# A change to a kernel

A Trainium2 kernel in raw Bass. Each change is traced through the code before it is run; then its result is given, and at the end why.

## The inputs

From the reference program:

~~~python
kernel_name = 'mk_decoder_postln_d2_seqx_r8_9d69ae'
~~~

The reference program's inputs, by name, type and shape:

~~~text
x: float32 [8, 256, 128]
ctx_768: float32 [8, 1601, 96]
mask_BxS2_bk0: bool [8, 1601]
L0_attn_Wq: float32 [128, 128]
L0_attn_Wk: float32 [128, 128]
L0_attn_Wv: float32 [128, 128]
L0_attn_Wo: float32 [128, 128]
L0_xattn_Wq: float32 [128, 128]
L0_xattn_bq: float32 [128]
L0_xattn_Wk: float32 [96, 128]
L0_xattn_bk: float32 [128]
L0_xattn_Wv: float32 [96, 128]
L0_xattn_bv: float32 [128]
L0_ffn_gate_w: float32 [32, 128]
L0_ffn_gate_bias: float32 [32]
L0_ffn_w_gate: float32 [32, 64, 128]
L0_ffn_w_up: float32 [32, 64, 128]
L0_ffn_w_down: float32 [32, 128, 64]
L0_ffn_sh_gate: float32 [128, 128]
L0_ffn_sh_up: float32 [128, 128]
L0_ffn_sh_down: float32 [128, 128]
L1_attn_W_q: float32 [128, 128]
L1_attn_b_q: float32 [128]
L1_attn_W_k: float32 [128, 128]
L1_attn_b_k: float32 [128]
L1_attn_W_v: float32 [128, 128]
L1_attn_b_v: float32 [128]
L1_attn_W_o: float32 [128, 128]
L1_attn_b_o: float32 [128]
L1_attn_rel_k_table: float32 [5, 8]
L1_attn_rel_v_table: float32 [5, 8]
L1_xattn_Wq: float32 [768, 128]
L1_xattn_bq: float32 [768]
L1_xattn_Wk: float32 [768, 96]
L1_xattn_bk: float32 [768]
L1_xattn_Wv: float32 [768, 96]
L1_xattn_bv: float32 [768]
L1_xattn_Wo: float32 [128, 768]
L1_xattn_bo: float32 [128]
L1_ffn_gate_W: float32 [8, 128]
L1_ffn_expert_W: float32 [8, 128, 128]
L1_ffn_out_W: float32 [128, 128]
~~~

## The kernel

This version passes the check below. Parts that the changes do not touch are left out, as marked.

~~~python
from contextlib import ExitStack
import concourse.bass as bass
from concourse import mybir
F32 = mybir.dt.float32
F16 = mybir.dt.float16
BF16 = mybir.dt.bfloat16
I32 = mybir.dt.int32
U8 = mybir.dt.uint8
ALU = mybir.AluOpType
ACT = mybir.ActivationFunctionType
AX = mybir.AxisListType
P = 128
NB, SEQ, D = 8, 256, 128
QT = SEQ // P
CTX, DC = 1601, 96
NK = (CTX + P - 1) // P
# ... lines 17 to 19 left out
XH, XD = 12, 64
KE = DC + 3
SHIFT = DC
NE, EI = 32, 64
EC = NE * EI // P
# ... lines 25 to 28 left out
CHUNKS = [(0, 401), (401, 400), (801, 400), (1201, 400)]
NPAIR = (NK + 1) // 2
class Count:
    def __init__(self, sem, per):
        self.sem, self.per = sem, per
    def at(self, b, n):
        assert 1 <= n <= self.per, (n, self.per)
        return b.n * self.per + n
class Batch:
    def __init__(self, n, odd):
        self.n, self.odd = n, odd
    def plus(self, k):
        return Batch(self.n + k, (self.odd + k) % 2)
    def known(self, *which):
        return isinstance(self.n, int) and self.n in which
    def next_head(self, h):
        if h < XH:
            return self, h
        return (None, None) if self.known(NB - 1) else (self.plus(1), h - XH)
# ... lines 48 to 64 left out
def counted(pieces, n):
    taken = 0
    for p in pieces:
        taken += 1
        yield
# ... lines 70 to 77 stand in the diff
LANES = P // SLOT
SHIFT_UNIT = 16.0
def key_block(g):
# ... lines 81 to 87 left out
def decoder_kernel(nc, d, out, dve_steps):
    ctx = ExitStack()
    with ctx:
        def sb(name, shape, dt=F32):
            return ctx.enter_context(nc.sbuf_tensor(name, shape, dt))
        def count(name, per=1):
            return Count(ctx.enter_context(nc.semaphore(name)), per)
# ... lines 95 to 99 left out
        xq_h = sb("xq_h", [KE, XH, SEQ], F16)
# ... lines 101 to 124 left out
        before = const("before")
# ... lines 126 to 159 left out
        ident16 = sb("ident16", [P, P], F16)
# ... lines 161 to 172 left out
        a_mat = sb("a_mat", [P, 1 + XH, KE])
        a_c = sb("a_c", [KE, 1 + XH])
        g_mat = sb("g_mat", [DC + 1, 1 + XH, D + 1])
# ... lines 176 to 184 left out
                self.xt = sb("xt" + c, [P, 1 + SEQ])
# ... lines 186 to 190 left out
                self.xmax = sb("xmax" + c, [P, QT, 4])
                self.xneg = sb("xneg" + c, [P, QT], F16)
                self.xo = sb("xo" + c, [DC + 1, SEQ])
                self.xr = sb("xr" + c, [P, QT])
        front, cross = Side("_f"), Side("_x")
# ... lines 196 to 216 left out
        contexts = [Context(), Context()]
# ... lines 218 to 247 left out
        ps = ctx.enter_context(nc.psum_tensor("ps", [P, 8, 512], F32))
        def bank(i, rows=P, c0=0, n=512):
            return ps[0:rows, i, c0:c0 + n]
# ... lines 251 to 270 left out
        folded = ctx.enter_context(nc.semaphore("folded"))
# ... lines 272 to 279 left out
        xt_ready = [count(f"xt_ready{n}") for n in range(6)]
# ... lines 281 to 312 left out
        tok_lo = count("tok_lo")
        def heads_(name, per):
            return [count(f"{name}0", per), count(f"{name}1", per * XH)]
# ... lines 316 to 323 stand in the diff
        xa_s = heads_("xa_s", NPAIR)
        xa_e = heads_("xa_e", NPAIR)
        xa_l = heads_("xa_l", NPAIR)
        xa_pv = heads_("xa_pv", 1)
        xa_o = heads_("xa_o", 1)
        xa_f = heads_("xa_f", 1)
        xa_a = heads_("xa_a", 1)
# ... lines 331 to 350 left out
        def run(eng, sublayer, begin=lambda part, i=None: None):
# ... lines 352 to 366 left out
            with eng.Fori(2, NB, 2) as i:
                begin(2, i)
                for odd in range(2):
# ... lines 370 to 373 left out
                    fronts(b, stream, PIECES[4] - IN_X0, 5, 2, 3)
            begin(3)
            stream = chain(part(6, last.plus(-1)), part(4, last))
            for _ in range(PIECES[6] + IN_X0):
                next(stream)
            fronts(last.plus(1), stream, PIECES[4] - IN_X0, 5)
# ... lines 380 to 394 stand in the diff
        def _(sp):
            for t, src in first_loads:
                sp.dma_start(t, src).then_inc(loaded_first, 16)
# ... lines 398 to 402 left out
            def load_context(b):
                if not b.known(0):
                    sp.wait_ge(c_lo.sem, c_lo.at(b.plus(-1), 1))
                    sp.wait_ge(c_ext.sem, c_ext.at(b.plus(-1), 1))
                sp.dma_start(ct32[0:DC, :], d["ctxT"][at_(b)].rearrange("a c k -> (a c) k")).then_inc(ct_in.sem, 16)
                sp.dma_start(mrow_u8[DC + 2:DC + 3, :], d["mask"][at_(b), :]).then_inc(ct_in.sem, 16)
            def load_tokens(b):
                if not b.known(0):
                    sp.wait_ge(tok_lo.sem, tok_lo.at(b.plus(-1), 1))
# ... lines 412 to 441 left out
            sp.wait_ge(x_out.sem, 16 * NB + 16)
        @block.tensor
        def _(pe):
# ... lines 445 to 447 left out
            def folding(_):
# ... lines 449 to 452 left out
                for h in range(1 + XH):
# ... lines 454 to 458 left out
                    mm(bank(h % 2, KE, 256, 1), wk, bq, start=False, stop=True, skip_group_check=True).then_inc(folded, 1)
                    yield
                for h in range(XH):
# ... lines 462 to 464 left out
                    mm(ps[DC:DC + 1, 2 + h % 2, 0:D], x1b[:, 2, h:h + 1], x1wo[:, h, :], start=True, stop=True,
                       skip_group_check=True).then_inc(folded, 1)
# ... lines 467 to 482 left out
            def self_attention(b, i):
                xt = front.xt
# ... lines 485 to 487 left out
                if i == 0 and not b.known(0):
                    pe.wait_ge(sa_r[1].sem, sa_r[1].at(b.plus(-1), 1))
                pe.wait_ge(xt_ready[3 * i].sem, xt_ready[3 * i].at(b, 1))
# ... lines 491 to 501 left out
                else:
                    mm(bank(5, P, 0, 3 * D), xt[:, 1:1 + P], w1tok, start=True, stop=True).then_inc(sa_tok[i].sem, 1)
                yield
                if i == 1:
                    pe.wait_ge(sa_v[i].sem, sa_v[i].at(b, 1))
                    mm(bank(5, P, 0, 2 * D), xt[:, 0:P], w1tok[:, D:], start=True, stop=True).then_inc(sa_tok[i].sem, 1)
# ... lines 508 to 526 left out
                if i == 1:
                    pe.wait_ge(sa_sc[1].sem, sa_sc[1].at(b, 2))
                    mm(bank(7, P, 0, 3 * D), xt[:, 1 + P:1 + 2 * P], w1tok, start=True, stop=True).then_inc(sa_tok[i].sem, 1)
                    pe.wait_ge(sa_sc[1].sem, sa_sc[1].at(b, 3))
                    mm(bank(5, P, 0, 2 * D), xt[:, P:2 * P], w1tok[:, D:], start=True, stop=True).then_inc(sa_tok[i].sem, 1)
# ... lines 532 to 534 left out
                for g in range(0, 12, 2):
# ... lines 536 to 547 left out
                    for k in range(len(heads)):
                        for n in (g, g + 1):
# ... lines 550 to 552 left out
                            rows = slice(SLOT * (h % LANES), SLOT * (h % LANES + 1))
                            m = mm(tiles(bank((6, 7, 5)[n % 3]), w)[:, k, :], qs[rows, h // LANES, t * P:(t + 1) * P], ks[rows, h // LANES, 0:w],
# ... lines 555 to 563 stand in the diff
                        for t in range(QT):
                            at = (2 * half + k) * LANES
                            m = mm(bank(5 + 2 * half, P, k * SEQ + t * P, P), nms[:, t, at:at + LANES, :].rearrange("p h r -> p (h r)"),
                                   ident16[:], start=(k == 0 and t == 0), stop=True, skip_group_check=True)
# ... lines 568 to 625 left out
            def context_attention(b):
# ... lines 627 to 629 left out
                pe.wait_ge(xt_ready[1].sem, xt_ready[1].at(b, 1))
                mm(bank(6, KE, 0, SEQ), a_mat[:, 0, :], front.xt[:, 1:1 + SEQ], start=True, stop=True).then_inc(xa_q[0].sem, 1)
# ... lines 632 to 635 left out
                for q in range(8):
                    if q >= 3:
                        pe.wait_ge(xa_xd[0].sem, xa_xd[0].at(b, q - 2))
                    t, (k0, n) = q // 4, CHUNKS[q % 4]
                    mm(bank(5 + q % 3, P, 0, n), x0q_h[:, 0, t * P:(t + 1) * P], c.h[:, k0:k0 + n], start=True, stop=True).then_inc(xa_x[0].sem, 1)
# ... lines 641 to 643 left out
                pe.wait_ge(xa_nm[0].sem, xa_nm[0].at(b, 1))
# ... lines 645 to 659 left out
                pe.wait_ge(xa_mc[0].sem, xa_mc[0].at(b, 1))
# ... lines 661 to 676 left out
                pe.wait_ge(xa_o[0].sem, xa_o[0].at(b, 1))
                for t in range(QT):
                    m = mm(ps[:, 6, t * 256:t * 256 + D + 1], front.xo[:, t * P:(t + 1) * P], g_mat[:, 0, :],
                           start=(t == 0), stop=True, skip_group_check=True)
                m.then_inc(xa_f[0].sem, 1)
                yield
# ... lines 683 to 696 stand in the diff
                if p == 0:
                    pe.wait_ge(xa_mc[1].sem, xa_mc[1].at(b, h + 1))
                if n >= 2:
                    pe.wait_ge(xa_e[1].sem, xa_e[1].at(b, n - 1))
                elif not b.known(0):
                    pe.wait_ge(xa_e[1].sem, xa_e[1].at(b.plus(-1), TOTAL - 1 + n))
# ... lines 703 to 709 left out
            def values(b, h, p):
                c, n = contexts[b.odd], NPAIR * h + p
                pe.wait_ge(xa_l[1].sem, xa_l[1].at(b, n + 1))
                if p == 0 and h > 0:
                    pe.wait_ge(xa_o[1].sem, xa_o[1].at(b, h))
                elif p == 0 and not b.known(0):
                    pe.wait_ge(xa_o[1].sem, xa_o[1].at(b.plus(-1), XH))
                for j, (kt, k_) in enumerate(pair_tiles(p)):
                    o = bank(3, DC + 1, 0, SEQ)
                    mm(o, c.tok_h[0:k_, kt, :], xp_high(n, k_, j * SEQ, SEQ), start=(kt == 0), stop=False, skip_group_check=True)
                    mm(o, c.tok_l[0:k_, kt, :], xp_high(n, k_, j * SEQ, SEQ), start=False, stop=False, skip_group_check=True)
                    m = mm(o, c.tok_h[0:k_, kt, :], xp_l[0:k_, n % 3, j * SEQ:(j + 1) * SEQ], start=False, stop=(kt == NK - 1),
# ... lines 722 to 754 stand in the diff
                pe.wait_ge(xt_ready[4].sem, xt_ready[4].at(b, 1))
                for h in range(3):
                    if h:
                        pe.wait_ge(xa_ql[1].sem, xa_ql[1].at(b, h))
# ... lines 759 to 809 stand in the diff
            def experts(b):
                if not b.known(0, 1):
                    pe.wait_ge(ff_r.sem, ff_r.at(b.plus(-2), 1))
                transposes(b, 2)
                yield
                pe.wait_ge(xt_ready[2].sem, xt_ready[2].at(b, 1))
# ... lines 816 to 819 left out
                def up(c):
# ... lines 821 to 823 left out
                    mm(bank(6 + c % 2, P, SEQ, SEQ), wu[:, c, :], x, start=False, stop=True, skip_group_check=True).then_inc(me_gu.sem, 1)
# ... lines 825 to 851 left out
                pe.wait_ge(me_cc.sem, me_cc.at(b, EC // 2))
# ... lines 853 to 866 left out
            def last_ffn(b):
                transposes(b, 5)
                yield
                if b.known(NB - 2):
                    pe.wait_ge(sa_r[1].sem, sa_r[1].at(b.plus(1), 1))
                elif b.known(NB - 1):
                    pe.wait_ge(ff_r.sem, ff_r.at(b.plus(-1), 1))
                else:
                    pe.wait_ge(xa_a[0].sem, xa_a[0].at(b.plus(2), 1))
                pe.wait_ge(xt_ready[5].sem, xt_ready[5].at(b, 1))
                for t in range(QT):
                    xx = front.xt[:, 1 + t * P:1 + (t + 1) * P]
# ... lines 879 to 885 stand in the diff
                                 lambda: cross_steps(b, 0, CUT), lambda: last_ffn(b), lambda: cross_steps(b, CUT, XH), lambda: cross_start(b),
                                 lambda: folding(b), lambda: cross_end(b)][n]())
        @block.scalar
        def _(act):
            fn = nc.scalar.activation
            def stream(b, n):
                act.wait_ge(tr_ready[n].sem, tr_ready[n].at(b, 1))
                side, bk = (cross, 4) if n == 4 else (front, 5)
                nc.scalar.copy(side.xt[:, 1:1 + SEQ], bank(bk, P, 0, SEQ)).then_inc(xt_ready[n].sem, 1)
            def self_attention(b, i):
                stream(b, 3 * i)
                yield
                if i == 0:
# ... lines 899 to 904 left out
                    nc.scalar.copy(qk_h[:], qk[:, 0:2, :]).then_inc(sa_hi[0].sem, 1)
# ... lines 906 to 912 left out
                for n in range(4):
                    act.wait_ge(sa_sp[i].sem, sa_sp[i].at(b, n + 1))
                    to, bk = slots[:, n // 2, 2 * (n % 2):2 * (n % 2) + 2, :].rearrange("p g n -> p (g n)"), bank((6, 7, 5, 6)[n])
                    if n < 2:
                        nc.scalar.copy(to, bk).then_inc(sa_sc[i].sem, 1)
                    else:
                        fn(to, bk, ACT.Identity, bias=ones16[:, 0:1]).then_inc(sa_sc[i].sem, 1)
# ... lines 920 to 928 stand in the diff
                yield
                yield
# ... lines 931 to 937 left out
            def context_high(b):
                c = contexts[b.odd]
                if not b.known(0, 1):
                    act.wait_ge(xa_s[1].sem, xa_s[1].at(b.plus(-2), TOTAL))
# ... lines 942 to 944 left out
                fn(c.h[DC:KE, :], mrow_u8[DC:KE, :], ACT.Identity, bias=xcol[DC:KE, 1:2], scale=xcol[DC:KE, 0:1]).then_inc(c_ext.sem, 1)
                nc.scalar.copy(c.h[0:DC, :], ct32[0:DC, :]).then_inc(c_hi.sem, 1)
            def tokens_high(b):
                c = contexts[b.odd]
                act.wait_ge(tok_in.sem, tok_in.at(b, 32))
                if not b.known(0, 1):
                    act.wait_ge(xa_pv[1].sem, xa_pv[1].at(b.plus(-2), XH))
                nc.scalar.copy(c.tok_h[:, 0:NK - 1, :], raw_tok[:, 0:NK - 1, :])
                nc.scalar.copy(c.tok_h[0:LASTK, NK - 1, :], raw_tok[0:LASTK, NK - 1, :]).then_inc(tok_hi.sem, 1)
# ... lines 954 to 960 stand in the diff
                fn(q_high[:, h, :], bank(bk, KE, 0, SEQ), ACT.Identity, bias=a_c[:, u:u + 1]).then_inc(xa_qh[i].sem, 1)
            def exps(b, i, h, p):
                n = NPAIR * h + p
                act.wait_ge(xa_s[i].sem, xa_s[i].at(b, n + 1))
                w, k_ = (2 * SEQ, P) if p < NPAIR - 1 else (SEQ, LASTK)
                first_bank, scale = (6, 1.0) if i == 0 else (1, XD ** -0.5)
                fn(xp_slot(i, n)[0:k_, 0:w], bank(first_bank + n % 2, k_, 0, w), ACT.Exp, scale=scale).then_inc(xa_e[i].sem, 1)
            def sums(b, i, h):
                act.wait_ge(xa_pv[i].sem, xa_pv[i].at(b, h + 1))
                if h > 0:
                    act.wait_ge(xa_f[i].sem, xa_f[i].at(b, h))
                elif i == 1 and not b.known(0):
                    act.wait_ge(xa_f[1].sem, xa_f[1].at(b.plus(-1), XH))
                side, bk = (front, 5) if i == 0 else (cross, 3)
                nc.scalar.copy(side.xo[:], bank(bk, DC + 1, 0, SEQ)).then_inc(xa_o[i].sem, 1)
# ... lines 976 to 1004 left out
                yield
            def cross_steps(b, h_from, h_to):
# ... lines 1007 to 1014 stand in the diff
                        elif p == 1 and not b.known(0):
# ... lines 1016 to 1024 stand in the diff
                yield
                for _ in range(1 + NORM):
                    yield
            def experts(b):
# ... lines 1029 to 1034 left out
                for c in range(EC + 1):
# ... lines 1036 to 1038 left out
                    for k in range(EC // 2 if c == 0 else 0):
                        act.wait_ge(me_cb.sem, me_cb.at(b, k + 1))
                        nc.scalar.copy(spread(k), bank(7 - 2 * (k % 2))).then_inc(me_cc.sem, 1)
# ... lines 1042 to 1044 left out
                nc.scalar.copy(yt, bank(5, P, 0, SEQ)).then_inc(me_yt.sem, 1)
                yield
                for _ in range(NORM):
                    yield
            def last_ffn(b):
                stream(b, 5)
# ... lines 1051 to 1057 stand in the diff
                for _ in range(PIECES[8]):
                    yield
            run(act, lambda n, b: [lambda: self_attention(b, 0), lambda: context_attention(b), lambda: experts(b), lambda: self_attention(b, 1),
                                 lambda: cross_steps(b, 0, CUT), lambda: last_ffn(b), lambda: cross_steps(b, CUT, XH), lambda: cross_start(b),
                                 lambda: folding(b), lambda: cross_end(b)][n]())
        @block.gpsimd
        def _(pool):
# ... lines 1065 to 1079 left out
            def context_attention(b):
                c = contexts[b.odd]
                for piece in range(8):
                    if piece == 1:
                        pool.wait_ge(c_hi.sem, c_hi.at(b, 1))
                    if 1 <= piece < 5:
                        k0, n = CHUNKS[piece - 1]
# ... lines 1087 to 1114 left out
        def _(dve):
            v = nc.vector
            tt, ts, stt, red = v.tensor_tensor, v.tensor_scalar, v.scalar_tensor_tensor, v.tensor_reduce
            v.memset(xk_e, 0.0).then_inc(dve_self, 1)
            v.memset(x0k_e[:], 0.0).then_inc(dve_self, 1)
            v.memset(g_mat[:, :, D:D + 1], 0.0).then_inc(dve_self, 1)
# ... lines 1121 to 1145 left out
            red(ones16[:], ident[:, 0:P:SLOT], AX.X, ALU.add).then_inc(dve_self, 1)
            dve.wait_ge(dve_self, 10)
            ts(ones16[:], ones16[:], SHIFT_UNIT, None, ALU.mult).then_inc(made, 1)
            def folding(_):
# ... lines 1150 to 1167 left out
                v.tensor_copy(g_mat[:, 0, 0:D], x0v[:]).then_inc(made, 1)
                yield
                for h in range(1 + XH):
                    dve.wait_ge(folded, h + 1)
                    v.tensor_copy(a_mat[:, h, :], bank(h % 2, P, 0, KE)).then_inc(unfolded, 1)
                    xc = xcol[0:KE, 2:3] if h == 0 else xcol[0:KE, 3:4]
                    tt(a_c[:, h:h + 1], bank(h % 2, KE, 256, 1), xc, ALU.add).then_inc(unfolded, 1)
                    yield
                for h in range(XH):
                    dve.wait_ge(folded, 1 + XH + h + 1)
                    v.tensor_copy(g_mat[:, 1 + h, 0:D], bank(2 + h % 2, DC + 1, 0, D)).then_inc(unfolded, 1)
# ... lines 1179 to 1236 left out
            def self_attention(b, i):
                res, xs = front.res[0], source[3 * i]
                yield
                if i == 0:
                    dve.wait_ge(x_in.sem, x_in.at(b, 16))
# ... lines 1242 to 1247 stand in the diff
                    for t in range(QT):
                        for f in range(2):
# ... lines 1250 to 1259 stand in the diff
                        bk = 5 if t == 0 else 7
                        tt(tok[:, t, :, :].rearrange("p a n -> p (a n)"), bank(bk, P, 0, 3 * D), bias0[:].rearrange("p a n -> p (a n)"), ALU.add)
                        step(tt(v32[:], bank(bk, P, 2 * D, D), vfar[:], ALU.add))
# ... lines 1263 to 1272 left out
                    def shifted(t):
                        bk = 5
                        tt(tok1[:, t, :, :].rearrange("p a n -> p (a n)"), bank(bk, P, 0, 2 * D), bias1[:].rearrange("p a n -> p (a n)"), ALU.add).then_inc(sa_v[1].sem, 1)
# ... lines 1276 to 1290 left out
                    yield
                yield
                for g in range(12):
# ... lines 1294 to 1310 stand in the diff
                    step(tt(smax[:], smax[:], near[:, :, 0, :], ALU.max))
# ... lines 1312 to 1317 stand in the diff
                        m = stt(near[:, :, j, :], nm, SHIFT_UNIT, near[:, :, j, :], ALU.mult, ALU.add)
                    m.then_inc(sa_ne.sem, 1)
                    step(tt(res[:], xs[:], b1o.unsqueeze(1).to_broadcast([P, QT, D]), ALU.add))
# ... lines 1321 to 1327 left out
                if i == 1:
                    dve.wait_ge(sa_nx.sem, sa_nx.at(b, 1))
                    for t in range(QT):
# ... lines 1331 to 1344 stand in the diff
                    m = v.reciprocal(rden[64 * f:64 * f + 64, :], ps[64:128, 5, f * SEQ:(f + 1) * SEQ])
                    yield
                step(m)
                settle()
                for f in range(2):
                    m = tt(ot[64 * f:64 * f + 64, :], ps[0:64, 5, f * SEQ:(f + 1) * SEQ], rden[64 * f:64 * f + 64, :], ALU.mult)
                m.then_inc(sa_ot[i].sem, 1)
                for _ in range(QUOTIENTS - 1):
                    yield
                dve.wait_ge(sa_y[i].sem, sa_y[i].at(b, 1))
# ... lines 1355 to 1372 stand in the diff
                    dve.wait_ge(xa_mr[1].sem, xa_mr[1].at(b.plus(-1), XH))
                red(side.xneg[:], side.xmax[:], AX.X, ALU.max, negate=True).then_inc(xa_nm[i].sem, 1)
            def query_low(b, i, h):
                q_high, q_low, bk, u = (x0q_h, x0q_l, 6, 0) if i == 0 else (xq_h, xq_l, 4, 1 + h)
                dve.wait_ge(xa_qh[i].sem, xa_qh[i].at(b, h + 1))
                stt(q_low[:, h, :], bank(bk, KE, 0, SEQ), a_c[:, u:u + 1], q_high[:, h, :], ALU.add, ALU.subtract).then_inc(xa_ql[i].sem, 1)
            def add(b, i, h):
                side, res, b_y = (front, front.res[0], 6) if i == 0 else (cross, cross.res[b.odd], 0)
                dve.wait_ge(xa_f[i].sem, xa_f[i].at(b, h + 1))
# ... lines 1382 to 1386 left out
                m.then_inc(xa_a[i].sem, 1)
            def residual(b):
                dve.wait_ge(xs_ready[4].sem, xs_ready[4].at(b, 1))
                if not b.known(0, 1):
                    dve.wait_ge(xs_ready[5].sem, xs_ready[5].at(b.plus(-2), 1))
                step(tt(cross.res[b.odd][:], source[4][:], x1bo.unsqueeze(1).to_broadcast([P, QT, D]), ALU.add))
            def last_norm(b):
                dve.wait_ge(xa_a[1].sem, xa_a[1].at(b, XH))
                yield from normalise(b, 5, cross, cross.res[b.odd])
            def context_attention(b):
                yield
# ... lines 1398 to 1404 stand in the diff
                yield
                yield
                for _ in range(NPAIR + 1):
# ... lines 1408 to 1410 left out
                dve.wait_ge(xa_a[0].sem, xa_a[0].at(b, 1))
                yield from normalise(b, 2, front, front.res[0])
            def cross_start(b):
                residual(b)
                yield
# ... lines 1416 to 1446 stand in the diff
                            residual(b.plus(1))
                        bn, hn = b.next_head(h + 3)
                        if p == 6 and bn is not None:
                            query_low(bn, 1, hn)
# ... lines 1451 to 1456 left out
            def experts(b):
# ... lines 1458 to 1541 left out
                for c in range(EC + 1):
# ... lines 1543 to 1547 left out
                    else:
                        if c == 1:
                            dve.wait_ge(me_cc.sem, me_cc.at(b, EC // 2))
# ... lines 1551 to 1562 left out
            def last_ffn(b):
# ... lines 1564 to 1571 left out
                step(red(fs[:, 1, :], fp[:], AX.X, ALU.add))
                settle()
                step(v.reciprocal(fs[:, 1, :], fs[:, 1, :]))
# ... lines 1575 to 1580 stand in the diff
                settle()
                step(ts(fs[:, 3, :], fs[:, 2, :], -1.0, float(E2), ALU.mult, ALU.add))
                settle()
# ... lines 1584 to 1589 stand in the diff
                settle()
                for t in range(QT):
# ... lines 1592 to 1633 left out
def layouts(a):
# ... lines 1635 to 1646 left out
    bq, bk = a["L1_attn_b_q"], a["L1_attn_b_k"]
# ... lines 1648 to 1692 left out
~~~

## The check

Each version is built for the chip and then run in the instruction-level simulator with its race detector on. The run must end, and the outputs must be finite and agree with the reference within bounds. A version can fail by a data race, a semaphore race, a deadlock, NaN or inf, wrong values, a read of memory that it has not written, or a refusal by the build. The simulator fills memory that was never written with NaN and refuses most reads of bytes that still belong to an earlier tile.

## Change 1, to the kernel above

~~~diff
--- before.py
+++ after.py
@@ -70,8 +70,10 @@
     assert taken == n, (taken, n)
 def pair_tiles(p):
     return [(kt, P if kt < NK - 1 else LASTK) for kt in (2 * p, 2 * p + 1) if kt < NK]
-STREAM_CHUNKS = [[(1, 3)], [(1, 4)], [(1, 5), (1, 6)], [(1, 7)], [(2, 0)], [(2, 1)], [(2, 2)]]
-CHUNK_BANK = [0, 0, 0, 0, 4, 0, 4, 4]
+PARTS = [(0, 512), (512, 512), (1024, 512)]
+REST = (1536, 65)
+STREAM_PARTS = [[(1, 2)], [(1, 3)], [(1, 4)], [(1, 5)], [], [(2, 0)], [(2, 1)]]
+PART_BANK = [4, 0, 0, 4, 0, 4]
 STEPS = (114, 123, 328, 50, 41)
 SLOT = 32
 GROUPS = NH // 4
@@ -316,8 +318,8 @@
         xa_q = heads_("xa_q", 1)
         xa_qh = heads_("xa_qh", 1)
         xa_ql = heads_("xa_ql", 1)
-        xa_x = heads_("xa_x", 8)
-        xa_xd = heads_("xa_xd", 8)
+        xa_x = [count("xa_x0", 8), count("xa_x1", 7 * XH)]
+        xa_xd = [count("xa_xd0", 8), count("xa_xd1", 7 * XH)]
         xa_nm = heads_("xa_nm", 1)
         xa_mr = heads_("xa_mr", 1)
         xa_mc = heads_("xa_mc", 1)
@@ -380,15 +382,17 @@
             begin(4)
             alone(part(6, last), part(9, last), part(5, last))
         NORM = 6
-        SELF = [(1, 40), (1, 20), (3, 40), (2, 25), (4, 40), (1, 60), (1, 20), (6, 30), (3, 50), (0, 40)]
+        SELF = [(1, 40), (1, 20), (3, 40), (2, 25), (7, 20), (3, 15), (1, 60), (1, 20), (6, 30), (3, 50), (0, 40)]
         WEIGHT = [SELF, [(2, 60), (0, 30)], [(8, 54), (4, 47), (17, 40), (0, 47)], SELF, None, [(0, 30)]]
         CUT = 9
         IN_X0 = 13
         QUOTIENTS = 2
         TOKENS_AT = 2
+        NEAR, FFN = 2, 2
         LOADING = 4
+        SA = 23 + NEAR
         ROUTING = 5
-        PIECES = [20 + QUOTIENTS + NORM, 17 + NORM, EC + 4 + ROUTING + EC // 4 + NORM, 20 + QUOTIENTS + NORM, CUT * NPAIR, 2 + NORM,
+        PIECES = [SA + QUOTIENTS + NORM, 17 + NORM, EC + 4 + ROUTING + EC // 4 + NORM, SA + QUOTIENTS + NORM, CUT * NPAIR, 2 + FFN + NORM,
                   (XH - CUT) * NPAIR, 10, LOADING + 2 * XH + 4, 2 + NORM]
         TOTAL = XH * NPAIR
         @block.sync
@@ -555,9 +559,10 @@
                                    start=False, stop=True, skip_group_check=True)
                             if k == len(heads) - 1:
                                 m.then_inc(sa_x[i].sem, 1)
-                    if g % 4 == 2:
-                        yield
-                yield
+                    yield
+                yield
+                for _ in range(NEAR):
+                    yield
                 pe.wait_ge(sa_nm[i].sem, sa_nm[i].at(b, 1))
                 for half in range(2):
                     for k in range(2):
@@ -683,14 +688,20 @@
                 for _ in range(NORM):
                     yield
             def project(b, h):
-                mm(bank(4, KE, 0, SEQ), a_mat[:, 1 + h, :], cross.xt[:, 1:1 + SEQ], start=True, stop=True).then_inc(xa_q[1].sem, 1)
-            def chunk(b, h, q):
-                t, (k0, n) = q // 4, CHUNKS[q % 4]
-                mm(bank(CHUNK_BANK[q], P, 0, n), xq_h[:, h, t * P:(t + 1) * P], contexts[b.odd].h[:, k0:k0 + n], start=True, stop=True).then_inc(xa_x[1].sem, 1)
-            def max_row(b, h):
+                mm(bank(4, KE, 0, SEQ), a_mat[:, 1 + h, :], cross.xt[:, 1:1 + SEQ], start=True, stop=True, skip_group_check=True).then_inc(xa_q[1].sem, 1)
+            def part_max(b, h, q):
+                t, (k0, n) = q // 3, PARTS[q % 3]
+                mm(bank(PART_BANK[q], P, 0, n), xq_h[:, h, t * P:(t + 1) * P], contexts[b.odd].h[:, k0:k0 + n], start=True, stop=True).then_inc(xa_x[1].sem, 1)
+            def rest_max(b, h):
+                k0, n = REST
+                for t in range(QT):
+                    m = mm(ps[:, 0, t * 256 + D + 1:t * 256 + D + 1 + n], xq_h[:, h, t * P:(t + 1) * P], contexts[b.odd].h[:, k0:k0 + n],
+                           start=(t == 0), stop=True, skip_group_check=True)
+                m.then_inc(xa_x[1].sem, 1)
+            def max_row(b, h, opens=True):
                 pe.wait_ge(xa_nm[1].sem, xa_nm[1].at(b, h + 1))
                 for t in range(QT):
-                    m = mm(bank(4, 1, t * P, P), cross.xneg[:, t:t + 1], ident16[:], start=(t == 0), stop=True, skip_group_check=True)
+                    m = mm(bank(4, 1, SEQ + t * P, P), cross.xneg[:, t:t + 1], ident16[:], start=opens and t == 0, stop=True, skip_group_check=True)
                 m.then_inc(xa_mr[1].sem, 1)
             def scores(b, h, p):
                 c, n = contexts[b.odd], NPAIR * h + p
@@ -722,33 +733,41 @@
                            skip_group_check=True)
                 if p == NPAIR - 1:
                     m.then_inc(xa_pv[1].sem, 1)
-            def output(b, h):
-                pe.wait_ge(xa_o[1].sem, xa_o[1].at(b, h + 1))
-                bn, hn = b.next_head(h + 2)
-                if bn is None:
+            def output_and_rest(b, h, bn, hn):
+                if bn is not None:
+                    pe.wait_ge(xa_xd[1].sem, xa_xd[1].at(bn, 7 * hn + 5))
+                    rest_max(bn, hn)
+                elif h is not None:
                     pe.wait_ge(xa_a[1].sem, xa_a[1].at(b, h))
-                else:
-                    pe.wait_ge(xa_xd[1].sem, xa_xd[1].at(bn, 8 * hn + 6))
-                for t in range(QT):
-                    m = mm(ps[:, 0, t * 256:t * 256 + D + 1], cross.xo[:, t * P:(t + 1) * P], g_mat[:, 1 + h, :],
-                           start=(t == 0), stop=True, skip_group_check=True)
-                m.then_inc(xa_f[1].sem, 1)
-            def stream_chunk(b, h, q):
-                if q == 0 and h >= 3:
-                    pe.wait_ge(xa_a[1].sem, xa_a[1].at(b, h - 2))
+                if h is not None:
+                    pe.wait_ge(xa_o[1].sem, xa_o[1].at(b, h + 1))
+                    for t in range(QT):
+                        m = mm(ps[:, 0, t * 256:t * 256 + D + 1], cross.xo[:, t * P:(t + 1) * P], g_mat[:, 1 + h, :],
+                               start=(bn is None and t == 0), stop=True, skip_group_check=True)
+                    m.then_inc(xa_f[1].sem, 1)
+            def stream_part(b, h, q):
+                if q == 0 and h > 0:
+                    pe.wait_ge(xa_xd[1].sem, xa_xd[1].at(b, 7 * (h - 1) + 6))
                 elif q == 0 and not b.known(0):
-                    pe.wait_ge(xa_a[1].sem, xa_a[1].at(b.plus(-1), XH + h - 2))
-                elif q == 0 and h > 0:
-                    pe.wait_ge(xa_xd[1].sem, xa_xd[1].at(b, 8 * (h - 1) + 6))
-                elif q == 4:
+                    pe.wait_ge(xa_xd[1].sem, xa_xd[1].at(b.plus(-1), 7 * (XH - 1) + 6))
+                elif q == 1:
+                    if h >= 3:
+                        pe.wait_ge(xa_a[1].sem, xa_a[1].at(b, h - 2))
+                    elif not b.known(0):
+                        pe.wait_ge(xa_a[1].sem, xa_a[1].at(b.plus(-1), XH + h - 2))
+                    if h > 0:
+                        pe.wait_ge(xa_xd[1].sem, xa_xd[1].at(b, 7 * h))
+                    elif not b.known(0):
+                        pe.wait_ge(xa_xd[1].sem, xa_xd[1].at(b.plus(-1), 7 * XH))
+                elif q == 3:
                     bn, hn = b.next_head(h + 1)
                     if bn is None:
                         pe.wait_ge(xa_mc[1].sem, xa_mc[1].at(b, h))
                     else:
                         pe.wait_ge(xa_ql[1].sem, xa_ql[1].at(bn, hn + 1))
                 elif q:
-                    pe.wait_ge(xa_xd[1].sem, xa_xd[1].at(b, 8 * h + (q - 1 if q in (5, 6) else q)))
-                chunk(b, h, q)
+                    pe.wait_ge(xa_xd[1].sem, xa_xd[1].at(b, 7 * h + (2, 3, 4)[(2, 4, 5).index(q)]))
+                part_max(b, h, q)
             def cross_start(b):
                 transposes(b, 4)
                 yield
@@ -759,51 +778,58 @@
                     project(b, h)
                     yield
                 pe.wait_ge(xa_ql[1].sem, xa_ql[1].at(b, 3))
-                for q in range(8):
-                    stream_chunk(b, 0, q)
+                for q in range(6):
+                    if q == 3:
+                        pe.wait_ge(xa_xd[1].sem, xa_xd[1].at(b, 1))
+                    stream_part(b, 0, q)
                     if q % 2:
                         yield
+                output_and_rest(b, None, b, 0)
+                yield
                 max_row(b, 0)
                 yield
-                for q in range(3):
-                    stream_chunk(b, 1, q)
+                pe.wait_ge(xa_mc[1].sem, xa_mc[1].at(b, 1))
+                for q in range(2):
+                    stream_part(b, 1, q)
                 yield
             def cross_steps(b, h_from, h_to):
                 for h in range(h_from, h_to):
                     for p in range(NPAIR):
                         n = NPAIR * h + p
-                        for ahead, q in STREAM_CHUNKS[p]:
+                        joins = h == CUT and not b.known(NB - 1)
+                        for ahead, q in STREAM_PARTS[p]:
                             bn, hn = b.next_head(h + ahead)
                             if bn is not None:
-                                stream_chunk(bn, hn, q)
+                                if joins and p == 5:
+                                    pe.wait_ge(xt_ready[4].sem, xt_ready[4].at(b.plus(1), 1))
+                                stream_part(bn, hn, q)
                         bn, hn = b.next_head(h + 1)
-                        if p == 5 and bn is not None:
-                            if h == CUT and not b.known(NB - 1):
-                                pe.wait_ge(xt_ready[4].sem, xt_ready[4].at(b.plus(1), 1))
-                            max_row(bn, hn)
+                        if p == 6 and bn is not None:
+                            b2, h2_ = b.next_head(h + 2)
+                            if b2 is not None:
+                                pe.wait_ge(xa_xd[1].sem, xa_xd[1].at(b2, 7 * h2_ + 1))
+                            b3, h3 = b.next_head(h + 3)
+                            if b3 is not None:
+                                project(b3, h3)
+                            max_row(bn, hn, b3 is None)
                         scores(b, h, p)
-                        if h == CUT and p == 4 and not b.known(NB - 1):
-                            pe.wait_ge(xa_nm[1].sem, xa_nm[1].at(b, h + 2))
+                        if joins and p == 4:
+                            pe.wait_ge(xa_xd[1].sem, xa_xd[1].at(b, 7 * (h + 1) + 6))
                             transposes(b.plus(1), 4)
-                        bn, hn = b.next_head(h + 3)
-                        if p == 6 and bn is not None:
-                            bm, hm = b.next_head(h + 1)
-                            pe.wait_ge(xa_mc[1].sem, xa_mc[1].at(bm, hm + 1))
-                            project(bn, hn)
                         if n >= 2:
                             values(b, *divmod(n - 2, NPAIR))
                         elif not b.known(0):
                             values(b.plus(-1), *divmod(TOTAL + n - 2, NPAIR))
-                        if p == 3 and h > 0:
-                            output(b, h - 1)
-                        elif p == 3 and not b.known(0):
-                            output(b.plus(-1), XH - 1)
+                        if p == 4:
+                            prev = (b, h - 1) if h > 0 else (b.plus(-1), XH - 1) if not b.known(0) else (b, None)
+                            if prev[1] is not None or bn is not None:
+                                output_and_rest(*prev, bn, hn)
                         yield
             def cross_end(b):
                 values(b, XH - 1, NPAIR - 2)
                 values(b, XH - 1, NPAIR - 1)
                 yield
-                output(b, XH - 1)
+                output_and_rest(b, XH - 1, None, None)
                 yield
                 for _ in range(NORM):
                     yield
@@ -879,7 +905,8 @@
                     mm(bank(6, P, t * E2, E2), xx, f_gate, start=(t == 0), stop=True, skip_group_check=True)
                     m = mm(bank(7, P, t * 2 * D, 2 * D), xx, f_m[:], start=(t == 0), stop=True, skip_group_check=True)
                 m.then_inc(ff_l.sem, 1)
-                yield
+                for _ in range(1 + FFN):
+                    yield
                 for _ in range(NORM):
                     yield
             run(pe, lambda n, b: [lambda: self_attention(b, 0), lambda: context_attention(b), lambda: experts(b), lambda: self_attention(b, 1),
@@ -920,9 +947,11 @@
                 yield
                 yield
                 yield
-                for _ in range(3):
-                    yield
-                yield
+                for _ in range(6):
+                    yield
+                yield
+                for _ in range(NEAR):
+                    yield
                 if i == 1:
                     act.wait_ge(sa_ne.sem, sa_ne.at(b, 1))
                     fn(near[:], near[:], ACT.Exp, scale=SA_SCALE).then_inc(sa_nx.sem, 1)
@@ -954,7 +983,7 @@
             def row(b, i, h):
                 act.wait_ge(xa_mr[i].sem, xa_mr[i].at(b, h + 1))
                 q_high = x0q_h if i == 0 else xq_h
-                nc.scalar.copy(q_high[SHIFT:SHIFT + 1, h, :], bank(4 + (i == 0), 1, 0, SEQ)).then_inc(xa_mc[i].sem, 1)
+                nc.scalar.copy(q_high[SHIFT:SHIFT + 1, h, :], bank(5, 1, 0, SEQ) if i == 0 else bank(4, 1, SEQ, SEQ)).then_inc(xa_mc[i].sem, 1)
             def query(b, i, h):
                 act.wait_ge(xa_q[i].sem, xa_q[i].at(b, h + 1))
                 q_high, bk, u = (x0q_h, 6, 0) if i == 0 else (xq_h, 4, 1 + h)
@@ -1007,8 +1036,11 @@
                 for h in range(h_from, h_to):
                     for p in range(NPAIR):
                         bn, hn = b.next_head(h + 1)
-                        if p == 5 and bn is not None:
+                        if p == 6 and bn is not None:
                             row(bn, 1, hn)
+                            b3, h3 = b.next_head(h + 3)
+                            if b3 is not None:
+                                query(b3, 1, h3)
                         exps(b, 1, h, p)
                         if p == 1 and h > 0:
                             sums(b, 1, h - 1)
@@ -1016,9 +1048,6 @@
                             sums(b.plus(-1), 1, XH - 1)
                         if h == CUT and p == 4 and not b.known(NB - 1):
                             stream(b.plus(1), 4)
-                        bn, hn = b.next_head(h + 3)
-                        if p == 6 and bn is not None:
-                            query(bn, 1, hn)
                         yield
             def cross_end(b):
                 sums(b, 1, XH - 1)
@@ -1051,7 +1080,8 @@
                 yield
                 act.wait_ge(ff_d.sem, ff_d.at(b, 1))
                 fn(fp[:], fp[:], ACT.Exp).then_inc(ff_e.sem, 1)
-                yield
+                for _ in range(1 + FFN):
+                    yield
                 for _ in range(NORM):
                     yield
             def folding(_):
@@ -1242,6 +1272,7 @@
                     for j in range(2):
                         dve.wait_ge(sa_proj[0].sem, sa_proj[0].at(b, j + 1))
                         tt(qtmp[:, j, :], bank(6 + j), rope.rearrange("p a n -> p (a n)"), ALU.mult).then_inc(sa_rope.sem, 1)
+                    yield
                     dve.wait_ge(sa_rope.sem, sa_rope.at(b, 2))
                     tt(qk[:, 0:2, :], qtmp[:, 0:2, 0:SEQ], qtmp[:, 0:2, SEQ:], ALU.add).then_inc(sa_qk.sem, 1)
                     dve.wait_ge(sa_v[0].sem, sa_v[0].at(b, 1))
@@ -1250,10 +1281,11 @@
                             m = tt(value_slots(v_l, t, f, 0), bank(5, P, t * P + f * HALF * HD, HALF * HD).rearrange("p (h c) -> p h c", c=HD),
                                    value_slots(v_h, t, f, 0), ALU.subtract)
                     m.then_inc(sa_vl.sem, 1)
+                    yield
                     dve.wait_ge(sa_qk.sem, sa_qk.at(b, 1))
                     dve.wait_ge(sa_hi[0].sem, sa_hi[0].at(b, 1))
                     tt(qk_l[:], qk[:, 0:2, :], qk_h[:], ALU.subtract).then_inc(sa_lo[0].sem, 1)
-                    for _ in range(5):
+                    for _ in range(3):
                         yield
                 else:
                     def token(t):
@@ -1294,17 +1326,19 @@
                     dve.wait_ge(sa_x[i].sem, sa_x[i].at(b, g + 1))
                     t, heads = row_block(g)
                     red(smax[:, t, heads[0]:heads[-1] + 1:LANES], tiles(bank((6, 7, 5)[g % 3]), (t + 1) * P), AX.X, ALU.max).then_inc(sa_xd[i].sem, 1)
-                    if g % 4 == 3:
+                    if g % 2:
                         yield
                 dve.wait_ge(sa_xd[i].sem, sa_xd[i].at(b, 12))
                 if i == 0:
                     ts(nm, smax[:], -1.0 / SHIFT_UNIT, None, ALU.mult).then_inc(sa_nm[0].sem, 1)
-                    yield
+                    for _ in range(1 + NEAR):
+                        yield
                 else:
                     dve.wait_ge(sa_v[1].sem, sa_v[1].at(b, 4))
                     tt(prod[:, :, 0, :], tok[:, :, 0, :], tok[:, :, 1, :], ALU.mult)
                     step(tt(prod[:, :, 1, :], tok[:, :, 0, :], tok1[:, :, 0, :], ALU.mult))
                     settle()
+                    yield
                     step(red(near[:], prod[:].rearrange("p t a (h c) -> p (t a h) c", c=HD), AX.X, ALU.add))
                     settle()
                     step(tt(near[:, :, 1, :], near[:, :, 1, :], first, ALU.add))
@@ -1312,6 +1346,7 @@
                     settle()
                     step(tt(smax[:], smax[:], near[:, :, 1, :], ALU.max))
                     settle()
+                    yield
                     ts(nm, smax[:], -1.0 / SHIFT_UNIT, None, ALU.mult).then_inc(sa_nm[1].sem, 1)
                     dve.wait_ge(sa_nm[1].sem, sa_nm[1].at(b, 1))
                     for j in range(2):
@@ -1331,14 +1366,16 @@
                         tt(prod[:, t, 0, :].rearrange("p (h c) -> p h c", c=HD), tok[:, t, 2, :].rearrange("p (h c) -> p h c", c=HD), over(near[:, t, 0, :], HD), ALU.mult)
                         m = tt(prod[:, t, 1, :].rearrange("p (h c) -> p h c", c=HD), tok1[:, t, 1, :].rearrange("p (h c) -> p h c", c=HD), over(near[:, t, 1, :], HD), ALU.mult)
                     step(m)
+                    yield
                     step(tt(esum[:], near[:, :, 0, :], near[:, :, 1, :], ALU.add))
                     settle()
                     for t in range(QT):
+                        yield
                         tt(wnear[:, t, :, 0, :], prod[:, t, 0, :].rearrange("p (f n) -> p f n", f=2), prod[:, t, 1, :].rearrange("p (f n) -> p f n", f=2), ALU.add)
                         for f in range(2):
                             m = v.tensor_copy(wnear[:, t, f, 1, :].rearrange("p (h c) -> p h c", c=HD), over(esum[:, t, f * HALF:(f + 1) * HALF], HD))
                     m.then_inc(sa_w.sem, 1)
-                for _ in range(6):
+                for _ in range(6 if i == 0 else 3):
                     yield
                 dve.wait_ge(sa_u[i].sem, sa_u[i].at(b, 1))
                 for f in range(2):
@@ -1355,18 +1392,24 @@
                 tt(res[:], tiles(bank(6, P, 0, SEQ)), xs[:] if i == 0 else res[:], ALU.add).then_inc(sa_r[i].sem, 1)
                 dve.wait_ge(sa_r[i].sem, sa_r[i].at(b, 1))
                 yield from normalise(b, 3 * i + 1, front, res)
-            def reduce_chunk(b, i, h, q):
-                side, bk = (front, 5 + q % 3) if i == 0 else (cross, CHUNK_BANK[q])
-                t, c = q // 4, q % 4
-                dve.wait_ge(xa_x[i].sem, xa_x[i].at(b, 8 * h + q + 1))
-                if i == 1 and q == 0 and h > 0:
+            def reduce_chunk(b, q):
+                dve.wait_ge(xa_x[0].sem, xa_x[0].at(b, q + 1))
+                red(front.xmax[:, q // 4, q % 4:q % 4 + 1], bank(5 + q % 3, P, 0, CHUNKS[q % 4][1]), AX.X, ALU.max).then_inc(xa_xd[0].sem, 1)
+            def reduce_part(b, h, q):
+                t, c = q // 3, q % 3
+                dve.wait_ge(xa_x[1].sem, xa_x[1].at(b, 7 * h + q + 1))
+                if q == 0 and h > 0:
                     dve.wait_ge(xa_nm[1].sem, xa_nm[1].at(b, h))
-                elif i == 1 and q == 0 and not b.known(0):
+                elif q == 0 and not b.known(0):
                     dve.wait_ge(xa_nm[1].sem, xa_nm[1].at(b.plus(-1), XH))
-                red(side.xmax[:, t, c:c + 1], bank(bk, P, 0, CHUNKS[c][1]), AX.X, ALU.max).then_inc(xa_xd[i].sem, 1)
+                red(cross.xmax[:, t, c:c + 1], bank(PART_BANK[q], P, 0, PARTS[c][1]), AX.X, ALU.max).then_inc(xa_xd[1].sem, 1)
+            def reduce_rest(b, h):
+                dve.wait_ge(xa_x[1].sem, xa_x[1].at(b, 7 * h + 7))
+                rest = ps[:, 0, :].rearrange("p (t n) -> p t n", n=256)[:, :, D + 1:D + 1 + REST[1]]
+                red(cross.xmax[:, :, 3], rest, AX.X, ALU.max).then_inc(xa_xd[1].sem, 1)
             def highest(b, i, h):
                 side = (front, cross)[i]
-                dve.wait_ge(xa_xd[i].sem, xa_xd[i].at(b, 8 * h + 8))
+                dve.wait_ge(xa_xd[i].sem, xa_xd[i].at(b, 8 if i == 0 else 7 * h + 7))
                 if i == 1 and h > 0:
                     dve.wait_ge(xa_mr[1].sem, xa_mr[1].at(b, h))
                 elif i == 1 and not b.known(0):
@@ -1398,7 +1441,7 @@
                 query_low(b, 0, 0)
                 yield
                 for q in range(8):
-                    reduce_chunk(b, 0, 0, q)
+                    reduce_chunk(b, q)
                     if q % 2:
                         yield
                 highest(b, 0, 0)
@@ -1416,31 +1459,34 @@
                 for h in range(3):
                     query_low(b, 1, h)
                     yield
-                for q in range(8):
-                    reduce_chunk(b, 1, 0, q)
-                    if q == 7:
-                        highest(b, 1, 0)
+                for q in range(6):
+                    reduce_part(b, 0, q)
                     if q % 2:
                         yield
-                yield
-                for q in range(3):
-                    reduce_chunk(b, 1, 1, q)
+                reduce_rest(b, 0)
+                highest(b, 1, 0)
+                yield
+                yield
+                for q in range(2):
+                    reduce_part(b, 1, q)
                 yield
             def cross_steps(b, h_from, h_to):
                 norm = None
                 for h in range(h_from, h_to):
                     for p in range(NPAIR):
-                        for ahead, q in STREAM_CHUNKS[p]:
+                        for ahead, q in STREAM_PARTS[p]:
                             bn, hn = b.next_head(h + ahead)
                             if bn is not None:
-                                reduce_chunk(bn, 1, hn, q)
-                                if q == 7:
-                                    highest(bn, 1, hn)
-                        if norm is not None and NPAIR * h + p < 4 + NORM:
+                                reduce_part(bn, hn, q)
+                        bn, hn = b.next_head(h + 1)
+                        if p == 4 and bn is not None:
+                            reduce_rest(bn, hn)
+                            highest(bn, 1, hn)
+                        if norm is not None and NPAIR * h + p < 5 + NORM:
                             next(norm)
-                        if p == 3 and h > 0:
+                        if p == 4 and h > 0:
                             add(b, 1, h - 1)
-                        elif p == 3 and not b.known(0):
+                        elif p == 4 and not b.known(0):
                             add(b.plus(-1), 1, XH - 1)
                             norm = last_norm(b.plus(-1))
                         if h == CUT and p == 4 and not b.known(NB - 1):
@@ -1575,6 +1621,7 @@
                 settle()
                 step(tt(fp[:], fp[:], over(fs[:, 1, :], E2), ALU.mult))
                 settle()
+                yield
                 step(ts(fq[:], fp[:], 0.3, None, ALU.is_gt))
                 settle()
                 step(red(fs[:, 2, :], fq[:], AX.X, ALU.add))
@@ -1584,6 +1631,7 @@
                 tt(fs[:, 3, :], fs[:, 3, :], fp[:, :, 0], ALU.mult)
                 step(tt(fs[:, 2, :], fs[:, 2, :], fp[:, :, 1], ALU.mult))
                 settle()
+                yield
                 for t in range(QT):
                     m = stt(res[:, t, :], bank(7, P, t * 2 * D, D), fs[:, 3, t:t + 1], xs[:, t, :], ALU.mult, ALU.add)
                 step(m)
~~~

### Trace

1. The diff, hunk by hunk.
- Constants: max pieces become `PARTS` (3 × 512 keys) plus `REST` (65). `PART_BANK` is [4,0,0,4,0,4]. `STREAM_PARTS` is new.
- `xa_x[1]` and `xa_xd[1]` now count 7 per head.
- `SELF`, `PIECES`, `NEAR`, `FFN`, `SA` give new piece counts, with yields added on PE, ACT and DVE.
- PE: `part_max`, `rest_max` (bank 0, columns 129:194 and 385:450), `max_row` (bank 4, columns 256:512), `output_and_rest`, `stream_part`, `cross_start`, `cross_steps`.
- ACT: `row` reads bank 4 columns 256:512. `row` and `query` both sit at p=6.
- DVE: `reduce_part`, `reduce_rest`, `highest`. `add` moves to p=4.

2. Shapes. 1536+65 = 1601 = CTX. A part is 512 fp32, exactly one bank. In each 256-column half the output takes 0:129 and the rest takes 129:194, so they are disjoint. `xmax` keeps four columns, three parts and the rest, all written before `highest`.

3. Piece counts. `PIECES[0]` goes from 20 to 25, +5.
- PE: 3 yields (g = 2, 6, 10) become 6, plus NEAR, +5.
- ACT: +3 +2.
- DVE i=0: +2 −2 +3 +2 = +5.
- DVE i=1: +3 +2, then +1 +2 −3, again +5.
- `SELF` sums to 28 before (20+2+6) and 33 after (25+2+6).
- `last_ffn` is +2 on all three engines.
- `cross_start` on PE: old 1+3+4+1+1 = 10, new 1+3+3+1+1+1 = 10. DVE: 1+3+3+1+1+1 = 10.
- `norm` starts one step later and its bound goes from 4+NORM to 5+NORM, so `next(norm)` runs at n=5..10, six times as before.
- The pool's piece code is left out.

4. Counter order. For head H=h+1, PE issues q0 and q1 one head earlier (p=5, p=6), then q2..q5 at p=0..3 and the rest at p=4. The increments are 7H+1..7H+7. DVE reduces in the same order, so `7 * h + q + 1` and `7 * h + 7` name the intended events.

5. Is bank 0 free for each write in a middle head h?
- p=0: q2 waits 7H+2, the reduce of q1.
- p=2: q4 waits 7H+3, the reduce of q2.
- p=4: `rest_max` waits `7 * hn + 5`, the reduce of q4.
- p=6: q1 of h+2 waits `xa_a` at (h+2)−2 = h, the `add` of head h−1. It also waits `7 * h` for that head, the rest reduce.

These four waits cover the writes that open the bank.

6. The output matmul at p=4 is a second write into bank 0 after `rest_max`. PE runs in this order:
- `rest_max(bn, hn)`, ending in `m.then_inc(xa_x[1].sem, 1)`;
- `pe.wait_ge(xa_o[1].sem, xa_o[1].at(b, h + 1))`;
- two matmuls into `ps[:, 0, t * 256:t * 256 + D + 1]`.

DVE's `reduce_rest` waits only `xa_x` at `7 * h + 7` and then reads `ps[:, 0, :]` columns 129:194 and 385:450, on all 128 partitions. Does anything order that read against the output write?

First trip with both: batch 0, h=1, p=4, `prev = (b, 0)`, hn=2.
- PE waits `xa_xd` ≥ 19. `rest_max` then raises `xa_x` to 21.
- PE waits `xa_o` ≥ 1, raised by ACT's `sums` at p=1, which has no tie to DVE's rest reduce.
- DVE is released by `xa_x` = 21 and raises `xa_xd` to 21 when done. PE first waits for 21 at p=6, after the output.
- DVE's wait on `xa_f` sits in `add`, after `reduce_rest` in its stream.

So the write and the read are unordered in both directions. The bytes are disjoint, but the Trainium skill, "PSUM — Partial Sum Buffer", states that two engines on one bank × quadrant collide even at different columns, and that guards must go by bank. The old `output` waited `8 * hn + 6`, which covered the last bank-0 reduce, and that cover is gone. This is a bank conflict, and the timing favours overlap, since the same increment releases DVE while PE proceeds.

7. Written-bits in bank 0. `rest_max` with `start=(t == 0)` clears the bank's bits on four quadrants and sets only the rest columns. The output with start False finds its bits clear and overwrites. With `bn is None` it opens the bank itself. The values are sound.

8. Bank 4 in a middle head.
- p=1: q3 waits `xa_ql` for the query projected at the previous p=6. That `query_low` follows `xa_qh`, and ACT ran `row` before `query`, so `row`'s read is covered through that chain.
- p=3: q5 waits 7H+4.
- p=5: q0 of h+2 waits 7(h+1)+6.
- p=6: PE waits `7 * h2_ + 1`, then runs `project` (columns 0:256, start True) and `max_row` (columns 256:512, start False).

`project` clears bits on quadrants 0-3 (99 rows), so `max_row` overwrites. ACT's `row` waits `xa_mr`, after both writes, then `query`, and DVE's `query_low` follows `xa_qh`. The three engines are chained.

With `joins`, `transposes` waits `7 * (h + 1) + 6`, and q0 at p=5 waits `xt_ready[4]`, which closes that use. In the last batch at h=10, `b2` is None, and `xa_nm` for head 11 implies the q5 reduce.

9. `cross_start`.
- q0 follows `xa_ql` ≥ 3, and q3 waits `xa_xd` ≥ 1.
- q1 is the first bank-0 write, with no wait in batch 0.
- `output_and_rest(b, None, b, 0)` writes no output, so step 6's conflict is absent here.
- `max_row` waits `xa_nm`, which implies reduces 1..7.
- q0 of head 1 follows `xa_mc` ≥ 1. q1 waits 7.
- At h=0, p=4, batch 0, `prev[1]` is None, so again only the rest is written.

10. Deadlock? At p=4 DVE needs the rest, and PE issues it after `scores` and `values`, which depend on ACT and on `xa_l`, whose producer is left out. At p=6 PE's `max_row` needs `xa_nm` from DVE's p=4, and ACT's `row` precedes `exps` as PE's `max_row` precedes `scores`. PE's waits at p=5 and p=6 name DVE events of p≤5. `highest` waits `xa_mr` from the previous p=6. No cycle appears in the printed lines.

11. Weighing. Counts, shapes, written-bits and bank 4 close, and no build refusal or cycle is visible. The one fault is step 6: PE's output write and DVE's `reduce_rest` read of bank 0 with nothing ordering them, missing on every schedule from batch 0, h=1, p=4. The accesses share no bytes, so the report depends on the detector working by bank; the check lists bank conflicts among data races. The run should fail there as a data race.

Verdict before the run: it fails with a data race (chance of passing: 30 in 100).

### Result

The version failed with a data race.

~~~text
PsumBankConflict: PSUM bank conflict (core 0): DVE READ(ps) and the earlier PE WRITE(ps) both use PSUM bank 0, partitions 0-31, and nothing orders them: the earlier instruction is PE instruction #1051 and engine DVE is only synchronized with PE instructions through #1049.
Prior Instruction I-1511 :  PE Matmult out=[dt.float32@ps_set+256:[[4096, 128], [1, 129]]] in=[dt.float32@g_mat_set+129:[[1677, 97], [1, 129]], dt.float32@xo_x_set+128:[[256, 97], [1, 128]]] start_tensor_calc=False stop_tensor_calc=True tile_size=(128, 128) tile_position=(0, 0)  update:S[xa_f1]++1
Current Instruction I-14156 : DVE TensorReduce wait:S[xa_x1]>=21 out=[dt.float32@xmax_x_set+3:[[8, 128], [4, 2]]] in=[dt.float32@ps_set+129:[[4096, 128], [256, 2], [1, 65]]] op=AluOpType.max axis=AxisListType.X  update:S[xa_xd1]++1
~~~

## Trying a fix

Step 6: PE #1051 is head 0's output `Matmult` into bank 0, and the DVE `TensorReduce` waiting `S[xa_x1]>=21` is head 2's `reduce_rest`; synchronization stops at #1049. PE must wait for `xa_xd` at `7 * hn + 7` between `rest_max` and the output.

~~~diff
--- before.py
+++ after.py
@@ -741,4 +741,6 @@
                     pe.wait_ge(xa_a[1].sem, xa_a[1].at(b, h))
                 if h is not None:
+                    if bn is not None:
+                        pe.wait_ge(xa_xd[1].sem, xa_xd[1].at(bn, 7 * hn + 7))
                     pe.wait_ge(xa_o[1].sem, xa_o[1].at(b, h + 1))
                     for t in range(QT):
~~~

The wait places `reduce_rest` before the output write, and `add` still follows through `xa_f`. DVE reaches `reduce_rest` before `add` at p=4 and needs nothing from the output, so no cycle appears. Counts stay in range: `7 * hn + 7` is at most 84. With `bn` None the `xa_a` wait already covers bank 0. The remaining risk is a second fault behind the first, in the rescheduled pieces or left-out lines; a pass is likelier than not. Chance of passing: 77 in 100.

The patched version passed the check.

The run confirms the cure in simulation; the patched version was not run on a chip. The new wait supplies the missing order on bank 0, and the new parts and their counts stay. It rules out that the output matmuls of one head start before `reduce_rest` of the head two further on finishes, which is the overlap that made the conflict. `cross_start` issues no output there, so it needs no such wait. The added yields passed only together with the rest.

## Why change 1 failed

The rule that decides the case is that PSUM must be guarded by bank and quadrant, not by address. The Trainium skill, "PSUM — Partial Sum Buffer", says that two engines there at once collide even on disjoint columns, with an error status and wrong reads, so on a chip the fault is real whenever the two accesses overlap.

The trace in hindsight. Step 6 decided it, down to the trip and the count. Step 3 miscounted: the first entries of `SELF` sum to 22 before and 28 after, not 28 and 33. Those totals belong to `PIECES[0]`, of which 20 and 25 are only the first term. Step 11 says that the check lists bank conflicts among data races, but the printed check does not name them; only the result classes this one as a data race. Neither slip touches the fault. The result settles the doubt in step 11: the detector works by bank, and disjoint columns do not excuse the pair. Steps 3 and 10 rested partly on left-out lines (the pool's pieces, the producer of `xa_l`). The patched version differs only by one wait in `output_and_rest`, so those lines held no fault in simulation. The trace named no second fault.

To carry over. When a change packs two results into different columns of one PSUM bank, check that another engine's read of that bank is ordered against every matmul that writes the bank in the same quadrants, not only after the one that wrote the columns being read: either the read is released by the last of these writes, or the later write waits for the read.
